# A change to a kernel

A Trainium2 kernel in raw Bass. Each change is traced through the code before it is run; then its result is given, and at the end why.

## The inputs

The reference program's inputs, by name, type and shape:

~~~text
x: float32 [128, 32, 128]
ctx_1024: float32 [128, 257, 128]
mask_1x1xSxS2_ik0: int32 [1, 1, 32, 257]
L0_xattn_Wq: float32 [128, 128]
L0_xattn_bq: float32 [128]
L0_xattn_Wk: float32 [128, 128]
L0_xattn_bk: float32 [128]
L0_xattn_Wv: float32 [128, 128]
L0_xattn_bv: float32 [128]
L0_xattn_Wo: float32 [128, 128]
L0_xattn_bo: float32 [128]
L0_attn_u_w: float32 [128, 384]
L0_attn_u_b: float32 [384]
L0_attn_v_w: float32 [128, 384]
L0_attn_v_b: float32 [384]
L0_attn_o_w: float32 [384, 128]
L0_attn_o_b: float32 [128]
L0_attn_pos_w: float32 [1, 64]
L0_attn_pos_b: float32 [64]
L0_attn_lw0: float32 [64, 64]
L0_attn_lb0: float32 [64]
L0_attn_lw1: float32 [64, 64]
L0_attn_lb1: float32 [64]
L0_attn_lw2: float32 [64, 64]
L0_attn_lb2: float32 [64]
L0_attn_out_w: float32 [64, 384]
L0_attn_out_b: float32 [384]
L0_ffn_gate_weight: float32 [8, 128]
L0_ffn_w_gate: float32 [8, 64, 128]
L0_ffn_w_up: float32 [8, 64, 128]
L0_ffn_w_down: float32 [8, 128, 64]
L0_ffn_ws_gate: float32 [128, 128]
L0_ffn_ws_up: float32 [128, 128]
L0_ffn_ws_down: float32 [128, 128]
L1_xattn_Wq: float32 [128, 128]
L1_xattn_bq: float32 [128]
L1_xattn_Wk: float32 [128, 128]
L1_xattn_bk: float32 [128]
L1_attn_W_in: float32 [512, 128]
L1_attn_conv_w: float32 [256, 1, 4]
L1_attn_conv_b: float32 [256]
L1_attn_W_x: float32 [33, 256]
L1_attn_W_dt: float32 [256, 1]
L1_attn_b_dt: float32 [256]
L1_attn_A_log: float32 [16]
L1_attn_D_param: float32 [256]
L1_attn_W_out: float32 [128, 256]
L1_attn_ln_g: float32 [256]
L1_attn_ln_b: float32 [256]
L1_ffn_P_w: float32 [64, 128]
L1_ffn_U1: float32 [12, 64]
L1_ffn_U2: float32 [12, 64]
L1_ffn_U3: float32 [12, 64]
L1_ffn_W1: float32 [12, 128, 128]
L1_ffn_W2: float32 [12, 128, 128]
L1_ffn_b2: float32 [12, 128]
~~~

## The kernel

This version passes the check below. Parts that the changes do not touch are left out, as marked.

~~~python
import numpy as np
from contextlib import ExitStack
import concourse.bass as bass
import concourse.mybir as mybir
F32 = mybir.dt.float32
BF16 = mybir.dt.bfloat16
I32 = mybir.dt.int32
ALU = mybir.AluOpType
ACT = mybir.ActivationFunctionType
AX = mybir.AxisListType
P = 128
NB, S, D = 128, 32, 128
S2 = 257
BT = P // S
T = NB // BT
BANK = 512
EPS = 1e-5
XH, XD = 16, 8
CH = 4
# ... lines 20 to 24 left out
    def sem(name):
        g.sems.append(nc.alloc_semaphore(f"{prefix}_{name}"))
        return g.sems[-1]
# ... lines 28 to 33 left out
    def sb(name, shape, dt=F32):
        return ctx.enter_context(nc.sbuf_tensor(f"{prefix}_{name}", shape, dt))
# ... lines 36 to 40 left out
        sem = sem_maker(nc, g, "ld")
        x_in, stats_done = sem("x_in"), sem("stats_done")
        block = ctx.enter_context(nc.Block())
        @block.sync
        def _(sp):
            sp.dma_start(g.x[:, :, :], g.dram["x"].rearrange("(t b) s d -> (b s) t d", b=BT)).then_inc(x_in, 16)
            sp.dma_start(g.ident[:, :], g.dram["c_ident"]).then_inc(x_in, 16)
            sp.wait_ge(x_in, 32)
        @block.vector
        def _(dve):
            dve.wait_ge(x_in, 32)
            with dve.Fori(0, T) as t:
                nc.vector.bn_stats(g.bn[:, t, :], g.x[:, t, :]).then_inc(stats_done, 1)
            dve.wait_ge(stats_done, T)
def norm_coefficients(nc, g, act, dve, step, w, width=D):
# ... lines 56 to 73 left out
def stage_cross0(nc, g):
    scale = 1.0 / float(np.sqrt(XD))
    with ExitStack() as ctx:
        sem = sem_maker(nc, g, "x0")
        sb, ps = tensor_makers(nc, ctx, "x0")
        w_qkv = sb("w_qkv", [P, 3, D])
        w_o = sb("w_o", [P, D])
        w_om = sb("w_om", [P, CH, D])
        cols = sb("cols", [P, 3])
# ... lines 83 to 92 left out
        ctx_t = [sb(f"ctx_t{p}", [P, BT * S2]) for p in range(2)]
# ... lines 94 to 97 left out
        kT = [sb(f"kT{p}", [P, BT * S2]) for p in range(2)]
# ... lines 99 to 108 left out
        ctx_last = sb("ctx_last", [P, BT, CH])
        rsum_b = sb("rsum_b", [P, BT * CH, S])
        lnw = sb("lnw", [P, 4, T])
# ... lines 112 to 114 left out
        m_ps = ps("m_ps", [P, BANK])
        w_in, mask_in = sem("w_in"), sem("mask_in")
        ctx_in = [sem(f"ctx_in{p}") for p in range(2)]
        one_ready = sem("one_ready")
        prep_dve, prep_pe, ln_step = sem("prep_dve"), sem("prep_pe"), sem("ln_step")
        xn_ready, xnT_psum, xnT_sb = sem("xn_ready"), sem("xnT_psum"), sem("xnT_sb")
        qT_psum, q_sb, qblk_sb = sem("qT_psum"), sem("q_sb"), sem("qblk_sb")
        k_psum, k_sb = sem("k_psum"), sem("k_sb")
        tails_psum, tails_sb = sem("tails_psum"), sem("tails_sb")
        v_psum, v_sb = sem("v_psum"), sem("v_sb")
# ... lines 125 to 128 left out
        ctx_last_sb, rsum_b_sb = sem("ctx_last_sb"), sem("rsum_b_sb")
        o_done, o_sb, on_sb = sem("o_done"), sem("o_sb"), sem("on_sb")
        biased = sem("biased")
        out_psum, x_sb, stats_sb = sem("out_psum"), sem("x_sb"), sem("stats_sb")
        block = ctx.enter_context(nc.Block())
# ... lines 134 to 146 left out
            def load(t, p):
                sp.dma_start(ctx_t[p][:, :].rearrange("d (b k) -> d b k", b=BT),
                             g.dram["ctxT"][bass.ds(t * BT, BT)].rearrange("b d k -> d b k")).then_inc(ctx_in[p], 16)
# ... lines 150 to 199 left out
        def _(pe):
            mm, tr = nc.tensor.matmul, nc.tensor.transpose
            def fill_xnT(t):
                pe.wait_ge(xn_ready, t + 1)
                tr(m_ps[:, 0:P], xn[:, :], g.ident[:, :]).then_inc(xnT_psum, 1)
            def fill_qT(t):
                pe.wait_ge(xnT_sb, t + 1)
# ... lines 207 to 225 stand in the diff
                    ins = mm(m_ps[:, j * D:(j + 1) * D], ctx_t[p][:, b * S2 + k * P:b * S2 + k * P + P],
                             w_qkv[:, 2, :], start=True, stop=True)
                ins.then_inc(v_psum, 1)
# ... lines 229 to 235 stand in the diff
                    mm(s_ps[u % 2][:, j, 0:S2], qblk[p][:, c * P:(c + 1) * P], kT[p][:, b * S2:(b + 1) * S2],
# ... lines 237 to 248 left out
                ins.then_inc(pT_psum, 1)
# ... lines 250 to 255 stand in the diff
                    for j in range(2):
# ... lines 257 to 279 left out
            def tile(t, p, prev, nxt):
                for u in range(UN):
# ... lines 282 to 289 left out
                        turn(t, p, u - 1)
# ... lines 291 to 296 stand in the diff
                            fill_ptail(1 - p)
                    if u == 1 and prev:
# ... lines 299 to 303 left out
                    if u == 3:
                        if prev:
# ... lines 306 to 311 stand in the diff
                        pe.wait_ge(q_sb, t + 2)
                        fill_k(t + 1, 1 - p, 0)
# ... lines 314 to 320 stand in the diff
            pe.wait_ge(prep_dve, 8)
            mm(m_ps[:, 0:D], bv_b[:, :], w_o[:, :], start=True, stop=True).then_inc(prep_pe, 1)
# ... lines 323 to 332 stand in the diff
            with pe.Fori(0, T // 2 - 1) as i:
# ... lines 334 to 364 left out
            def tile(t, p, prev, nxt):
                for u in range(UN):
                    exps(t, p, u)
                    if u == 1 and prev:
                        copy_o(t - 1)
                    if u in (4, 5) and nxt:
                        copy_k(t + 1, 1 - p, u - 4)
                    if u in (6, 7) and nxt:
                        copy_v(t + 1, 1 - p, u - 6)
# ... lines 374 to 386 left out
        def _(dve):
            vec = nc.vector
            def norm(t):
                vec.tensor_scalar(xn[:, :], g.x[:, t, :], g.rstd[:, bass.ds(t, 1)], g.shift[:, bass.ds(t, 1)],
                                  ALU.mult, ALU.add).then_inc(xn_ready, 1)
# ... lines 392 to 394 left out
            def copy_q(t):
                if not (isinstance(t, int) and t == 0):
                    dve.wait_ge(qblk_sb, t)
                dve.wait_ge(qT_psum, t + 1)
# ... lines 399 to 407 stand in the diff
                dve.wait_ge(scores_psum, t * UN + u + 1)
                vec.tensor_reduce(neg_max[p][:, 2 * u:2 * u + 2], s_ps[u % 2][:, :, 0:S2], AX.X, ALU.max,
# ... lines 410 to 436 left out
            def tile(t, p, prev, nxt):
                if nxt:
                    norm(t + 1)
                for u in range(UN):
# ... lines 441 to 452 left out
                            recip(t - 1, 1 - p)
# ... lines 454 to 469 stand in the diff
            vec.tensor_tensor(w_om[:, :, :], w_o[:, :].unsqueeze(1).to_broadcast([P, CH, D]),
                              headmask[:, :].unsqueeze(2).to_broadcast([P, CH, D]), ALU.mult).then_inc(prep_dve, 1)
# ... lines 472 to 479 left out
            norm(0)
# ... lines 481 to 486 stand in the diff
            with dve.Fori(0, T // 2 - 1) as i:
# ... lines 488 to 497 left out
def split_row(vec, dve, done, base, src, masks, work, out):
    hi, rest, f = work
    n = [base]
    def run(ins):
        ins.then_inc(done, 1)
        n[0] += 1
        dve.wait_ge(done, n[0])
    run(vec.tensor_copy(hi, src))
    run(vec.tensor_tensor(rest, src, hi, ALU.subtract))
    run(vec.tensor_scalar(f, hi, masks[:, 0:1], None, ALU.mult))
    run(vec.tensor_copy(hi, rest))
    run(vec.tensor_tensor(rest, rest, hi, ALU.subtract))
    run(vec.scalar_tensor_tensor(f, hi, masks[:, 1:2], f, ALU.mult, ALU.add))
    run(vec.tensor_copy(hi, rest))
    run(vec.scalar_tensor_tensor(f, hi, masks[:, 2:3], f, ALU.mult, ALU.add))
    run(vec.tensor_copy(out, f))
    return n[0]
E1 = 3 * D
R0 = 64
CB = E1 // P
SRMS_EPS = 1e-8
GAMMA = 0.99
def stage_mixer0(nc, g):
    with ExitStack() as ctx:
        sem = sem_maker(nc, g, "m0")
        sb, ps = tensor_makers(nc, ctx, "m0")
        w_uv = sb("w_uv", [P, 2, E1])
# ... lines 525 to 533 stand in the diff
        cdft = sb("cdft", [S, 3, P])
# ... lines 535 to 543 left out
        lnw = sb("lnw", [P, 4, T])
# ... lines 545 to 548 left out
        gated, gT = sb("gated", [P, E1]), sb("gT", [P, E1])
        m_ps = ps("m_ps", [P, BANK])
        t_ps = ps("t_ps", [P, BANK])
        uv_ps = [ps(f"uv_ps{n}", [P, BANK]) for n in range(2)]
        f_ps = [ps(f"f_ps{n}", [P, BANK]) for n in range(3)]
        y_ps = ps("y_ps", [P, BANK])
        w_in, line, ln_step, ready, bias_step = sem("w_in"), sem("line"), sem("ln_step"), sem("ready"), sem("bias_step")
        xn_ready, xnT_psum, xnT_sb = sem("xn_ready"), sem("xnT_psum"), sem("xnT_sb")
# ... lines 557 to 562 stand in the diff
            return g.dram[name].rearrange("(a n) -> a n", a=1)
        @block.sync
        def _(sp):
            def load(dst, src):
                sp.dma_start(dst, src).then_inc(w_in, 16)
            load(w_uv[:, 0, :], g.dram["L0_attn_u_w"])
            load(w_uv[:, 1, :], g.dram["L0_attn_v_w"])
# ... lines 570 to 576 stand in the diff
            load(cdft[:, :, :], g.dram["c_cdft"])
            load(pos[:, :], g.dram["c_pos"])
            load(pos_w[:, 0, :], g.dram["L0_attn_pos_w"])
            load(pos_w[:, 1, :], row("L0_attn_pos_b"))
            for n in range(3):
                load(lw[:, n, :], g.dram[f"L0_attn_lw{n}"])
            load(lb[:, :, :].rearrange("a n r -> a (n r)"), g.dram["c_lb"])
            load(out_w[:, :], g.dram["L0_attn_out_w"])
            load(out_b[:, :], row("L0_attn_out_b"))
        ROUND = 8
        @block.tensor
# ... lines 588 to 594 stand in the diff
                width = R0 if n < 4 else E1
# ... lines 596 to 598 left out
                mm(m_ps[0:S, 0:width], ones1[:, 0:S], bias, start=False, stop=True).then_inc(line, 1)
# ... lines 600 to 606 left out
            pe.wait_ge(bias_step, 9)
            def turn_xn(t):
                pe.wait_ge(xn_ready, t + 1)
                tr(m_ps[:, 0:P], xn[:, :], g.ident[:, :]).then_inc(xnT_psum, 1)
            def uv(t):
# ... lines 612 to 618 stand in the diff
# ... lines 619 to 631 left out
# ... lines 632 to 639 stand in the diff
                if nxt:
                    turn_xn(t + 1)
                transform(t)
                if nxt:
                    pe.wait_ge(u_sb, t + 1)
                    uv(t + 1)
                if prev:
                    if nxt:
                        pe.wait_ge(xnT_sb, t + 2)
                    project(t - 1)
                back(t)
                turn_gated(t)
# ... lines 652 to 662 left out
        def _(act):
# ... lines 664 to 673 left out
            def copy_gT(t):
                act.wait_ge(gT_psum, t + 1)
                nc.scalar.activation(gT[:, :], t_ps[:, 0:E1], ACT.Copy).then_inc(gT_sb, 1)
# ... lines 677 to 683 left out
# ... lines 684 to 694 stand in the diff
                dve.wait_ge(line, k + 3)
                vec.tensor_scalar(rr[:, n, 1:2], rr[:, n, 0:1], SRMS_EPS, None, ALU.add).then_inc(line, 1)
# ... lines 697 to 703 left out
            vec.tensor_copy(coef[:, :], m_ps[0:S, 0:E1]).then_inc(line, 1)
            dve.wait_ge(line, 4 * ROUND + 3)
            for n in range(3):
# ... lines 707 to 713 stand in the diff
# ... lines 714 to 716 left out
            def products(t):
                dve.wait_ge(sums_psum, t + 1)
                for n in range(3):
                    vec.tensor_tensor(prod[:, n, :], f_ps[n][:, 0:E1], mult[:, n, :], ALU.mult).then_inc(prod_sb, 1)
            def gate(t, p):
                dve.wait_ge(y_psum, t + 1)
# ... lines 723 to 728 stand in the diff
            def tile(t, p, prev, nxt):
                if nxt:
                    copy_xnT(t + 1)
                products(t)
                if nxt and not (isinstance(t, int) and t == T - 2):
                    norm(t + 2)
                if prev:
                    add_out(t - 1)
                gate(t, p)
# ... lines 738 to 750 left out
GT = 4
NG = T // GT
TOK = GT * P
NE, EI = 8, 64
RC = NE * EI // P
# ... lines 756 to 774 left out
    run(vec.tensor_copy(parts[0], hi), last=False)
    run(vec.tensor_tensor(rest, value, hi, ALU.subtract))
    run(vec.tensor_copy(hi, rest))
    run(vec.tensor_copy(parts[1], hi), last=False)
    run(vec.tensor_tensor(parts[2], rest, hi, ALU.subtract))
def stage_experts0(nc, g):
    with ExitStack() as ctx:
        sem = sem_maker(nc, g, "e0")
# ... lines 783 to 789 stand in the diff
        scores = sb("scores", [P, GT, NE + 8 - TOP0])
        r = {"sorted": sb("sorted", [P, GT, 8]), "taken": sb("taken", [P, GT, 8]),
             "marked": sb("marked", [P, GT, NE + 8 - TOP0]), "sel": sb("sel", [P, GT, NE])[:, :, :]}
# ... lines 793 to 799 stand in the diff
        g_ps = [ps(f"g_ps{p}", [P, BANK]) for p in range(2)]
        u_ps = [ps(f"u_ps{p}", [P, BANK]) for p in range(2)]
        w_ps = [ps(f"w_ps{p}", [P, BANK]) for p in range(2)]
        o_ps = ps("o_ps", [P, BANK])
        w_in, ln_step, pads = sem("w_in"), sem("ln_step"), sem("pads")
        xn_ready, xT_psum, xT_sb = sem("xn_ready"), sem("xT_psum"), sem("xT_sb")
        logits_psum, scores_sb, route = sem("logits_psum"), sem("scores_sb"), sem("route")
        wT_psum, wT_sb = sem("wT_psum"), sem("wT_sb")
# ... lines 808 to 810 left out
        N_LOADS = 5
        ROUTE_STEPS = 2 * GT + 13
        block = ctx.enter_context(nc.Block())
        @block.sync
        def _(sp):
            sp.dma_start(w_g[:, :, :].rearrange("p h n -> p (h n)"), g.dram["L0_gate_T"]).then_inc(w_in, 16)
            sp.dma_start(w_u[:, :, :].rearrange("p h n -> p (h n)"), g.dram["L0_up_T"]).then_inc(w_in, 16)
            sp.dma_start(w_d[:, :, :], g.dram["L0_down_T"].rearrange("(h p) n -> p h n", p=P)).then_inc(w_in, 16)
            sp.dma_start(w_r[:, :], g.dram["L0_ffn_gate_weight_T"]).then_inc(w_in, 16)
            sp.dma_start(spread[:, :, :].rearrange("r h n -> r (h n)"), g.dram["c_spread0"]).then_inc(w_in, 16)
# ... lines 821 to 901 left out
        def _(dve):
# ... lines 903 to 911 left out
            def routing(n):
# ... lines 913 to 928 left out
# ... lines 929 to 935 stand in the diff
                wait(dve, down, n * HC + h - 1)
                first = vec.tensor_tensor(hid[b][:, :], gate[b][:, :], u_ps[b][:, :], ALU.mult)
                if h < RC:
                    first.then_inc(mid_sb, 1)
                    dve.wait_ge(mid_sb, n * RC + h + 1)
                    vec.tensor_tensor(hid[b][:, :], hid[b][:, :], w_ps[b][:, :], ALU.mult).then_inc(hid_sb, 1)
# ... lines 942 to 950 left out
            def group(n, p, prev, nxt):
                for h in range(HC):
# ... lines 953 to 962 left out
                    if nxt and h == 4:
# ... lines 964 to 971 stand in the diff
# ... lines 972 to 991 left out
def stage_cross1(nc, g):
    inv = 1.0 / 32.0
    with ExitStack() as ctx:
        sem = sem_maker(nc, g, "x1")
        sb, ps = tensor_makers(nc, ctx, "x1")
        w_q, w_k = sb("w_q", [P, D]), sb("w_k", [P, D])
        cols = sb("cols", [P, 2])
        lnw = sb("lnw", [P, 4, T])
        ctx_t = [sb(f"ctx_t{p}", [P, BT, S2]) for p in range(2)]
# ... lines 1001 to 1012 left out
        w_in, ln_step = sem("w_in"), sem("ln_step")
        ctxT_in, ctx_in = ([sem(f"{n}{p}") for p in range(2)] for n in ("ctxT_in", "ctx_in"))
        xn_ready, xT_psum, xT_sb, q_psum, q_sb = (sem(n) for n in ("xn_ready", "xT_psum", "xT_sb", "q_psum", "q_sb"))
# ... lines 1016 to 1018 left out
        block = ctx.enter_context(nc.Block())
        W_LOADS = 4
# ... lines 1021 to 1095 left out
        def _(act):
            def step(t, p):
                o = 1 - p
                if inside(t + 2):
                    act.wait_ge(q_psum, t + 3)
                    nc.scalar.activation(qT[p][:, :], q_ps[:, 0:P], ACT.Identity, bias=cols[:, 0:1]).then_inc(q_sb, 1)
                if inside(t + 3):
                    act.wait_ge(xT_psum, t + 4)
                    nc.scalar.activation(xnT[o][:, :], x_ps[:, 0:P], ACT.Copy).then_inc(xT_sb, 1)
                if inside(t):
                    act.wait_ge(bias_sb, t + 1)
                    nc.scalar.activation(probs[p][:, :], s_ps[p][:, 0:S2], ACT.Exp, scale=inv, bias=bias[:, p:p + 1],
                                         accum_out=sums[:, p:p + 1]).then_inc(exp_sb, 1)
            norm_coefficients(nc, g, act, None, ln_step, lnw)
            act.wait_ge(w_in, 16 * W_LOADS)
            pipeline(act, step, 3, 0)
# ... lines 1112 to 1149 left out
DI, NS, TAPS = 256, 16, 4
DB = DI // P
# ... lines 1152 to 1156 left out
LN_Q = 4
def stage_scan1(nc, g):
    with ExitStack() as ctx:
        sb = tensor_makers(nc, ctx, "sc")[0]
# ... lines 1161 to 1166 left out
def scan_inputs(nc, g, uz, dt, xd):
    with ExitStack() as ctx:
        sem = sem_maker(nc, g, "si")
        sb, ps = tensor_makers(nc, ctx, "si")
        w_in_T = sb("w_in_T", [P, 2 * DI])
        taps = sb("taps", [P, TAPS, DI])
        w_c = sb("w_c", [P, TAPS, DI])
# ... lines 1174 to 1181 stand in the diff
        u = [sb(f"u{p}", [P, 2 * DI]) for p in range(2)]
        uT = [sb(f"uT{p}", [P, DI]) for p in range(2)]
# ... lines 1184 to 1190 stand in the diff
        block = ctx.enter_context(nc.Block())
        W_LOADS = 7
# ... lines 1193 to 1207 stand in the diff
            def step(t, p):
                if inside(t + 2):
                    pe.wait_ge(xn_ready, t + 3)
                    wait(pe, xT_sb, t + 2)
                    tr(x_ps[:, 0:P], xn[p % 2][:, :], g.ident[:, :]).then_inc(xT_psum, 1)
                if inside(t + 1):
                    pe.wait_ge(xT_sb, t + 2)
                    wait(pe, u_sb, t)
                    out = c_ps[(p + 1) % 2]
# ... lines 1217 to 1223 stand in the diff
                    pe.wait_ge(u_sb, t + 1)
# ... lines 1225 to 1228 left out
                if inside(t - 1):
                    pe.wait_ge(uT_sb, t)
                    wait(pe, xd_sb, t - 1)
# ... lines 1232 to 1238 stand in the diff
            def step(t, p):
# ... lines 1240 to 1242 left out
                    nc.scalar.activation(u[(p + 1) % 2][:, :], c_ps[(p + 1) % 2][:, :], ACT.Silu).then_inc(u_sb, 1)
# ... lines 1244 to 1249 stand in the diff
            for q in range(LN_Q):
# ... lines 1251 to 1261 left out
        def _(pool):
            def keep(t, p):
                pool.wait_ge(u_sb, t + 1)
                pool.sem_inc(waited, 1)
                nc.gpsimd.tensor_copy(uz[:, t, :], u[p][:, :]).then_inc(uz_sb, 1)
            with pool.Fori(0, T // 2) as i:
                keep(i * 2, 0)
                keep(i * 2 + 1, 1)
            pool.wait_ge(uz_sb, T)
        @block.vector
        def _(dve):
            vec = nc.vector
            def step(t, p):
                if inside(t + 3):
                    wait(dve, xT_psum, t + 2)
                    vec.tensor_scalar(xn[(p + 1) % 2][:, :], g.x[:, t + 3, :], g.rstd[:, bass.ds(t + 3, 1)],
                                      g.shift[:, bass.ds(t + 3, 1)], ALU.mult, ALU.add).then_inc(xn_ready, 1)
                if inside(t):
                    dve.wait_ge(uT_psum, t + 1)
                    vec.tensor_copy(uT[p % 2][:, :], u_ps[:, 0:DI]).then_inc(uT_sb, 1)
                if inside(t - 1):
                    dve.wait_ge(xd_psum, t)
                    vec.tensor_copy(xd[:, t - 1, :], d_ps[:, 0:XW]).then_inc(xd_sb, 1)
# ... lines 1285 to 1300 stand in the diff
                dve.wait_ge(ln_sb, q + 1)
                vec.scalar_tensor_tensor(dt[:, s, :], dt[:, s, :], 0.0, soft[:, s, :], ALU.max, ALU.add).then_inc(soft_sb, 1)
                dve.wait_ge(soft_sb, q + 1)
                vec.tensor_scalar(dt[:, s, :], dt[:, s, :], 1e-4, 10.0, ALU.max, ALU.min).then_inc(clip_sb, 1)
            dve.wait_ge(clip_sb, LN_Q)
def scan_states(nc, g, uz, dt, xd):
    with ExitStack() as ctx:
        sem = sem_maker(nc, g, "ss")
        sb, ps = tensor_makers(nc, ctx, "ss")
# ... lines 1310 to 1321 left out
        block = ctx.enter_context(nc.Block())
        @block.sync
        def _(sp):
            sp.dma_start(a[:, :], g.dram["L1_attn_A_log"].rearrange("(a n) -> a n", a=1).to_broadcast([P, NS])).then_inc(a_in, 16)
        @block.gpsimd
        def _(pool):
# ... lines 1328 to 1332 left out
            def add(t, p, q):
# ... lines 1334 to 1475 left out
        def _(pe):
            def unit(t, p, q):
                pe.wait_ge(h_sb, t * NQ + q + 1)
                pe.wait_ge(diag_sb, t * NQ + q + 1)
                if q == 0:
                    wait(pe, y_sb, t - 1)
                for m in range(NH):
                    ins = nc.tensor.matmul(y_ps[p][:, 0:DI], diag[q][:, m, :], h[q][:, m, :],
                                           start=(q == 0 and m == 0), stop=(q == NQ - 1 and m == NH - 1))
                ins.then_inc(y_psum, 1)
            for t in range(2):
                for q in range(NQ):
                    unit(t, t, q)
            with pe.Fori(1, T // 2) as i:
                for p in range(2):
                    for q in range(NQ):
                        unit(i * 2 + p, p, q)
# ... lines 1493 to 1495 left out
        sem = sem_maker(nc, g, "so")
        sb, ps = tensor_makers(nc, ctx, "so")
        ln_g, ln_b, d_p = sb("ln_g", [P, DI]), sb("ln_b", [P, DI]), sb("d_p", [P, DI])
        w_o = sb("w_o", [P, DB, D])
        lnw = sb("lnw", [P, 4, T])
# ... lines 1501 to 1505 left out
        w_in, stats, ln_step = sem("w_in"), sem("stats"), sem("ln_step")
        du_sb, skip_sb, yn_sb, mul_sb, add_sb, v_sb = (sem(n) for n in ("du_sb", "skip_sb", "yn_sb", "mul_sb", "add_sb", "v_sb"))
        vT_psum, vT_sb, o_psum, x_sb, moments = (sem(n) for n in ("vT_psum", "vT_sb", "o_psum", "x_sb", "moments"))
        block = ctx.enter_context(nc.Block())
        W_LOADS = 4
# ... lines 1511 to 1513 left out
        def _(sp):
            for dst, name in ((ln_g, "ln_g"), (ln_b, "ln_b"), (d_p, "D_param")):
                row = g.dram[f"L1_attn_{name}"].rearrange("(a n) -> a n", a=1)
                sp.dma_start(dst[:, :], row.to_broadcast([P, DI])).then_inc(w_in, 16)
            sp.dma_start(w_o[:, :, :], g.dram["L1_attn_W_out_T"].rearrange("(c p) n -> p c n", p=P)).then_inc(w_in, 16)
        @block.gpsimd
        def _(pool):
            def skips(n, p):
                wait(pool, add_sb, n - 1)
                nc.gpsimd.tensor_tensor(skip[p][:, :, :], uz[:, bass.ds(n * LN_Q, LN_Q), 0:DI], every(d_p), ALU.mult).then_inc(du_sb, 1)
                pool.wait_ge(du_sb, n + 1)
                nc.gpsimd.tensor_tensor(skip[p][:, :, :], skip[p][:, :, :], every(ln_b), ALU.add).then_inc(skip_sb, 1)
            pool.wait_ge(w_in, 16 * W_LOADS)
            skips(0, 0)
            skips(1, 1)
            with pool.Fori(1, NGS // 2) as i:
                skips(i * 2, 0)
                skips(i * 2 + 1, 1)
# ... lines 1532 to 1571 left out
        def _(act):
            norm_coefficients(nc, g, act, None, ln_step, lnw, DI)
            def copy(n, p):
                act.wait_ge(vT_psum, n + 1)
                for b in range(2):
                    nc.scalar.activation(vT[p][:, b, :], t_ps[:, b, :], ACT.Copy).then_inc(vT_sb, 1)
            with act.Fori(0, NGS // 2) as i:
                copy(i * 2, 0)
                copy(i * 2 + 1, 1)
# ... lines 1581 to 1610 left out
ME, MA = 12, 64
NR, TOP1 = 3, 3
MC = 2 * ME
def stage_experts1(nc, g):
    with ExitStack() as ctx:
        sem = sem_maker(nc, g, "e1")
# ... lines 1617 to 1624 stand in the diff
        xaT = sb("xaT", [MA, TOK])
# ... lines 1626 to 1629 left out
        ez, total, weight = sb("ez", [P, rows, ME]), sb("total", [P, rows]), sb("weight", [P, GT, NR, ME])
# ... lines 1631 to 1637 stand in the diff
        w_ps = [ps(f"w_ps{p}", [P, BANK]) for p in range(2)]
        h_ps, y_ps, o_ps = ps("h_ps", [P, BANK]), ps("y_ps", [P, BANK]), ps("o_ps", [P, BANK])
        w_in, ln_step, ready = sem("w_in"), sem("ln_step"), sem("ready")
        xn_ready, xT_psum, xT_sb, xa_psum, xa_sb = (sem(n) for n in ("xn_ready", "xT_psum", "xT_sb", "xa_psum", "xa_sb"))
        z_psum, route, exp_sb, waited = (sem(n) for n in ("z_psum", "route", "exp_sb", "waited"))
# ... lines 1643 to 1649 stand in the diff
        @block.sync
# ... lines 1651 to 1661 stand in the diff
            sp.wait_ge(x_out, 16 * NG)
        @block.tensor
        def _(pe):
            mm, tr = nc.tensor.matmul, nc.tensor.transpose
            def turn_x(n):
                pe.wait_ge(xn_ready, n * GT + GT)
# ... lines 1668 to 1685 left out
            def spread_weight(n, p, j):
# ... lines 1687 to 1694 stand in the diff
                if j == 0:
                    wait(pe, h_sb, n)
                mm([h_ps, y_ps][j // ME][:, :], w[:, j, :], scaled[j % 2][:, :], start=(j == 0),
                   stop=(j == ME - 1 or j == MC - 1)).then_inc(product, 1)
            def bias(n, p):
                wait(pe, y_sb, n)
                mm(y_ps[:, :], b2[:, :], w3T[p][:, :], start=True, stop=False).then_inc(b2_done, 1)
# ... lines 1702 to 1766 left out
        def _(dve):
# ... lines 1768 to 1803 left out
# ... lines 1804 to 1810 stand in the diff
                    dve.wait_ge(h_sb, n + 1)
                wait(dve, product, n * MC + j - 1)
                src = xnT[p] if j < ME else hT
                vec.tensor_tensor(scaled[j % 2][:, :], src[:, :], w_ps[j % 2][:, :], ALU.mult).then_inc(scaled_sb, 1)
# ... lines 1815 to 1818 left out
            def group(n, p, prev, nxt):
                for j in range(MC):
# ... lines 1821 to 1829 left out
                    if nxt and j == 15:
# ... lines 1831 to 1841 stand in the diff
# ... lines 1842 to 1851 left out
def build(nc, dram, out):
    with ExitStack() as ctx:
        g = Ctx()
        g.dram = dram
        g.out = out
        g.sems = []
        g.x_mid = nc.dram_tensor("x_mid", (NB, S, D), F32).ap()
        sb = tensor_makers(nc, ctx, "all")[0]
        g.x = sb("x", [P, T, D])
        g.bn = sb("bn", [P, T, 6])
# ... lines 1862 to 1875 left out
def shape_constants():
# ... lines 1877 to 1890 left out
    mults = three(re, re + im, im - re, 1.0) * GAMMA ** np.arange(S)
# ... lines 1892 to 1904 stand in the diff
        "c_headmask16": (p[:, None] // XD == np.arange(XH)).astype(np.float32),
# ... lines 1906 to 1908 left out
def kernel(**inputs):
# ... lines 1910 to 1931 left out
    dram = {k: nc.dram_tensor(k, v.shape, mybir.dt.from_np(v.dtype), kind="ExternalInput").ap()
# ... lines 1933 to 1936 left out
~~~

## The check

Each version is built for the chip and then run in the instruction-level simulator with its race detector on. The run must end, and the outputs must be finite and agree with the reference within bounds. A version can fail by a data race, a semaphore race, a deadlock, NaN or inf, wrong values, a read of memory that it has not written, or a refusal by the build. The simulator fills memory that was never written with NaN and refuses most reads of bytes that still belong to an earlier tile.

## Change 1, to the kernel above

~~~diff
--- before.py
+++ after.py
@@ -207,19 +207,18 @@
                 mm(m_ps[:, P:2 * P], w_qkv[:, 0, :], xnT[:, :], start=True, stop=True).then_inc(qT_psum, 1)
             def fill_k(t, p, n):
                 if n == 0:
-                    pe.wait_ge(ctx_in[p], (t - p) * 8 + 16)
+                    pe.wait_ge(tails_sb, t * 2 + 2)
                 else:
                     pe.wait_ge(k_sb, t * 2 + n)
                 mm(m_ps[:, :], w_qkv[:, 1, :], ctx_t[p][:, n * BANK:(n + 1) * BANK], start=True, stop=True).then_inc(k_psum, 1)
             def fill_tails(t, p):
+                pe.wait_ge(ctx_in[p], (t - p) * 8 + 16)
+                mm(m_ps[:, 2 * P:2 * P + BT], w_qkv[:, 1, :], ctx_t[p][:, 2 * BANK:BT * S2], start=True, stop=True)
+                pe.wait_ge(ctx_last_sb, t + 1)
+                mm(m_ps[0:BT * CH, 3 * P:4 * P], ctx_last[:, :, :], w_qkv[:, 2, :], start=True, stop=True).then_inc(tails_psum, 1)
+            def fill_v(t, p, n):
                 pe.wait_ge(k_sb, t * 2 + 2)
-                mm(m_ps[:, 0:BT], w_qkv[:, 1, :], ctx_t[p][:, 2 * BANK:BT * S2], start=True, stop=True)
-                pe.wait_ge(ctx_last_sb, t + 1)
-                mm(m_ps[0:BT * CH, P:2 * P], ctx_last[:, :, :], w_qkv[:, 2, :], start=True, stop=True).then_inc(tails_psum, 1)
-            def fill_v(t, p, n):
-                if n == 0:
-                    pe.wait_ge(tails_sb, t * 2 + 2)
-                else:
+                if n == 1:
                     pe.wait_ge(v_sb, t * 2 + 1)
                 for j in range(4):
                     b, k = 2 * n + j // 2, j % 2
@@ -229,7 +228,8 @@
             def scores(t, p, u):
                 if u == 0:
                     pe.wait_ge(qblk_sb, t + 1)
-                    pe.wait_ge(v_sb, t * 2 + 2)
+                    pe.wait_ge(tails_sb, t * 2 + 2)
+                    pe.wait_ge(k_sb, t * 2 + 2)
                 b = u // 2
                 for j in range(2):
                     c = b * CH + 2 * (u % 2) + j
@@ -250,6 +250,8 @@
             def attend(t, p, u):
                 pe.wait_ge(pT_sb, t * UN + u + 1)
                 b = u // 2
+                if u == 0:
+                    pe.wait_ge(v_sb, t * 2 + 2)
                 if u == 0 and not (isinstance(t, int) and t == 0):
                     pe.wait_ge(o_sb, t)
                 for k in range(2):
@@ -291,6 +293,7 @@
                     if u >= 2:
                         attend(t, p, u - 2)
                     if u == 0:
+                        pe.wait_ge(v_sb, t * 2 + 2)
                         if nxt:
                             fill_xnT(t + 1)
                         if prev:
@@ -306,6 +309,7 @@
                             fill_out(t - 1)
                         if nxt:
                             fill_qT(t + 1)
+                            fill_tails(t + 1, 1 - p)
                     if u == 4 and nxt:
                         if prev:
                             pe.wait_ge(x_sb, t)
@@ -314,7 +318,6 @@
                     if u == 5 and nxt:
                         fill_k(t + 1, 1 - p, 1)
                     if u == 6 and nxt:
-                        fill_tails(t + 1, 1 - p)
                         fill_v(t + 1, 1 - p, 0)
                     if u == 7 and nxt:
                         fill_v(t + 1, 1 - p, 1)
@@ -323,10 +326,10 @@
             pe.wait_ge(prep_dve, 9)
             fill_xnT(0)
             fill_qT(0)
+            fill_tails(0, 0)
             pe.wait_ge(q_sb, 1)
             fill_k(0, 0, 0)
             fill_k(0, 0, 1)
-            fill_tails(0, 0)
             fill_v(0, 0, 0)
             fill_v(0, 0, 1)
             tile(0, 0, False, True)
@@ -399,9 +402,9 @@
                 vec.tensor_scalar(qT[:, :], m_ps[:, P:2 * P], cols[:, 0:1], None, ALU.add).then_inc(q_sb, 1)
             def copy_tails(t, p):
                 dve.wait_ge(tails_psum, t + 1)
-                vec.tensor_scalar(kT[p][:, 2 * BANK:BT * S2], m_ps[:, 0:BT], cols[:, 1:2], None, ALU.add).then_inc(tails_sb, 1)
+                vec.tensor_scalar(kT[p][:, 2 * BANK:BT * S2], m_ps[:, 2 * P:2 * P + BT], cols[:, 1:2], None, ALU.add).then_inc(tails_sb, 1)
                 vec.tensor_tensor(v_tail[p][0:BT * CH, :].rearrange("r (c e) -> r c e", c=CH),
-                                  m_ps[0:BT * CH, P:2 * P].rearrange("r (c e) -> r c e", c=CH),
+                                  m_ps[0:BT * CH, 3 * P:4 * P].rearrange("r (c e) -> r c e", c=CH),
                                   tailmask[:, 1, :].unsqueeze(2).to_broadcast([BT * CH, CH, S]),
                                   ALU.mult).then_inc(tails_sb, 1)
             def maxes(t, p, u):
@@ -454,16 +457,15 @@
                     if u == 2 and prev:
                         normalise(t - 1)
                     if u == 3:
-                        if nxt and prev:
-                            dve.wait_ge(qT_psum, t + 2)
+                        if nxt:
+                            dve.wait_ge(tails_psum, t + 2)
                         if prev:
                             add_out(t - 1)
                         if nxt:
                             copy_q(t + 1)
+                            copy_tails(t + 1, 1 - p)
                     if u == 5 and prev:
                         moments(t - 1)
-                    if u == 6 and nxt:
-                        copy_tails(t + 1, 1 - p)
             norm_coefficients(nc, g, None, dve, ln_step, lnw)
             dve.wait_ge(w_in, 16 * 12)
             vec.tensor_copy(bv_b[:, :], cols[:, 2:3].to_broadcast([P, P])).then_inc(prep_dve, 1)
@@ -481,6 +483,7 @@
             dve.wait_ge(prep_pe, 1)
             vec.tensor_tensor(out_bias[:, :], m_ps[:, 0:D], bo_b[:, :], ALU.add).then_inc(prep_dve, 1)
             copy_xnT(0)
+            dve.wait_ge(tails_psum, 1)
             copy_q(0)
             copy_tails(0, 0)
             tile(0, 0, False, True)
@@ -525,9 +528,9 @@
         w_o = sb("w_o", [P, CB, D])
         uvb3 = sb("uvb3", [3, 2 * E1])
         b_hi, b_rest, b_f = sb("b_hi", [3, 2 * E1], BF16), sb("b_rest", [3, 2 * E1]), sb("b_f", [3, 2 * E1])
-        uvb = sb("uvb", [3, 2 * E1], BF16)
-        ob = sb("ob", [1, D])
-        ones3, ones1 = sb("ones3", [3, P], BF16), sb("ones1", [1, P])
+        uvb = sb("uvb", [P, 2 * E1], BF16)
+        ob = sb("ob", [P, D])
+        ones, ones1 = sb("ones", [P, P], BF16), sb("ones1", [1, P])
         rowmask = sb("rowmask", [3, 3])
         dft = sb("dft", [P, 3, P])
         idft = sb("idft", [P, 3, P])
@@ -557,6 +560,7 @@
         uv_psum, v_sb, u_sb = sem("uv_psum"), sem("v_sb"), sem("u_sb")
         sums_psum, prod_sb, y_psum, gated_sb = sem("sums_psum"), sem("prod_sb"), sem("y_psum"), sem("gated_sb")
         gT_psum, gT_sb, out_psum, x_sb, stats_sb = sem("gT_psum"), sem("gT_sb"), sem("out_psum"), sem("x_sb"), sem("stats_sb")
+        biased = sem("biased")
         N_LOADS = 19
         block = ctx.enter_context(nc.Block())
         def row(name):
@@ -570,7 +574,7 @@
             load(w_o[:, :, :], g.dram["L0_attn_o_w"].rearrange("(c p) n -> p c n", p=P))
             load(uvb3[:, 0:E1], row("L0_attn_u_b").to_broadcast([3, E1]))
             load(uvb3[:, E1:2 * E1], row("L0_attn_v_b").to_broadcast([3, E1]))
-            load(ob[:, :], row("L0_attn_o_b"))
+            load(ob[:, :], row("L0_attn_o_b").to_broadcast([P, D]))
             load(rowmask[:, :], g.dram["c_rowmask"])
             load(dft[:, :, :], g.dram["c_dft"])
             load(idft[:, :, :], g.dram["c_idft"])
@@ -588,7 +592,7 @@
         def _(pe):
             mm, tr = nc.tensor.matmul, nc.tensor.transpose
             pe.wait_ge(w_in, 16 * N_LOADS)
-            pe.wait_ge(ready, 2)
+            pe.wait_ge(ready, 3)
             for n in range(5):
                 if n:
                     pe.wait_ge(line, n * ROUND)
@@ -612,7 +616,7 @@
                 pe.wait_ge(xnT_sb, t + 1)
                 for n in range(2):
                     mm(uv_ps[n][:, 0:E1], xnT[:, :], w_uv[:, n, :], start=True, stop=False)
-                    ins = mm(uv_ps[n][:, 0:E1], ones3[:, :], uvb[:, n * E1:(n + 1) * E1], start=False, stop=True)
+                    ins = mm(uv_ps[n][:, 0:E1], ones[:, :], uvb[:, n * E1:(n + 1) * E1], start=False, stop=True)
                 ins.then_inc(uv_psum, 1)
             def transform(t):
                 pe.wait_ge(v_sb, t + 1)
@@ -632,8 +636,8 @@
             def project(t):
                 pe.wait_ge(gT_sb, t + 1)
                 for c in range(CB):
-                    mm(m_ps[:, 0:D], gT[:, c * P:(c + 1) * P], w_o[:, c, :], start=(c == 0), stop=False)
-                mm(m_ps[:, 0:D], ones1[:, :], ob[:, :], start=False, stop=True).then_inc(out_psum, 1)
+                    ins = mm(m_ps[:, 0:D], gT[:, c * P:(c + 1) * P], w_o[:, c, :], start=(c == 0), stop=(c == CB - 1))
+                ins.then_inc(out_psum, 1)
             def tile(t, prev, nxt):
                 if prev and not (isinstance(t, int) and t == 1):
                     pe.wait_ge(x_sb, t - 1)
@@ -684,11 +688,18 @@
             silus(T - 1, 1)
             copy_gT(T - 2)
             copy_gT(T - 1)
+        @block.gpsimd
+        def _(pool):
+            pool.wait_ge(w_in, 16 * N_LOADS)
+            with pool.Fori(0, T) as t:
+                pool.wait_ge(xn_ready, t + 1)
+                nc.gpsimd.tensor_tensor(g.x[:, t, :], g.x[:, t, :], ob[:, :], ALU.add).then_inc(biased, 1)
         @block.vector
         def _(dve):
             vec = nc.vector
             vec.memset(ones1[:, :], 1.0).then_inc(ready, 1)
-            vec.memset(ones3[:, :], 1.0).then_inc(ready, 1)
+            vec.memset(ones[:, :], 1.0).then_inc(ready, 1)
+            vec.memset(uvb[:, :], 0.0).then_inc(ready, 1)
             norm_coefficients(nc, g, None, dve, ln_step, lnw)
             for n in range(4):
                 k = n * ROUND
@@ -707,7 +718,8 @@
                 ins = vec.tensor_copy(mult[:, n, :], f_ps[n][:, 0:E1])
             ins.then_inc(line, 1)
             dve.wait_ge(w_in, 16 * N_LOADS)
-            split_row(vec, dve, bias_step, 0, uvb3[:, :], rowmask, (b_hi[:, :], b_rest[:, :], b_f[:, :]), uvb[:, :])
+            dve.wait_ge(ready, 3)
+            split_row(vec, dve, bias_step, 0, uvb3[:, :], rowmask, (b_hi[:, :], b_rest[:, :], b_f[:, :]), uvb[0:3, :])
             def norm(t):
                 vec.tensor_scalar(xn[:, :], g.x[:, t, :], g.rstd[:, bass.ds(t, 1)], g.shift[:, bass.ds(t, 1)],
                                   ALU.mult, ALU.add).then_inc(xn_ready, 1)
@@ -723,6 +735,7 @@
                 vec.tensor_tensor(gated[:, :], u[p][:, :], y_ps[:, 0:E1], ALU.mult).then_inc(gated_sb, 1)
             def add_out(t):
                 dve.wait_ge(out_psum, t + 1)
+                dve.wait_ge(biased, t + 1)
                 vec.tensor_tensor(g.x[:, t, :], g.x[:, t, :], m_ps[:, 0:D], ALU.add).then_inc(x_sb, 1)
                 dve.wait_ge(x_sb, t + 1)
                 vec.bn_stats(g.bn[:, t, :], g.x[:, t, :]).then_inc(stats_sb, 1)
@@ -783,7 +796,7 @@
         sb, ps = tensor_makers(nc, ctx, "e0")
         w_g, w_u, w_d = sb("w_g", [P, HC, P]), sb("w_u", [P, HC, P]), sb("w_d", [P, HC, D])
         w_r = sb("w_r", [P, NE])
-        spread = sb("spread", [3 * NE, RC, P], BF16)
+        spread = sb("spread", [P, RC, P], BF16)
         lnw = sb("lnw", [P, 4, T])
         xn = sb("xn", [P, GT, D])
         xnT = [sb(f"xnT{p}", [P, TOK]) for p in range(2)]
@@ -793,7 +806,7 @@
         total, weight = sb("total", [P, GT]), sb("weight", [P, GT, NE])
         part_hi, part_rest = sb("part_hi", [P, GT, NE], BF16), sb("part_rest", [P, GT, NE])
         parts = sb("parts", [P, GT, 3 * NE])
-        weightT = [sb(f"weightT{p}", [3 * NE, TOK], BF16) for p in range(2)]
+        weightT = [sb(f"weightT{p}", [P, TOK], BF16) for p in range(2)]
         gate = [sb(f"gate{p}", [P, TOK]) for p in range(2)]
         hid = [sb(f"hid{p}", [P, TOK]) for p in range(2)]
         m_ps = ps("m_ps", [P, BANK])
@@ -929,7 +942,7 @@
                 assert done[0] == ROUTE_STEPS
             def copy_weights(n, p):
                 dve.wait_ge(wT_psum, n + 1)
-                vec.tensor_copy(weightT[p][:, :], m_ps[0:3 * NE, :]).then_inc(wT_sb, 1)
+                vec.tensor_copy(weightT[p][0:3 * NE, :], m_ps[0:3 * NE, :]).then_inc(wT_sb, 1)
             def hidden(n, p, h):
                 b = (p + h) % 2
                 dve.wait_ge(gate_sb, n * HC + h + 1)
@@ -964,8 +977,10 @@
                         copy_weights(n + 1, 1 - p)
             vec.memset(scores[:, :, NE:], PAD).then_inc(pads, 1)
             vec.memset(r["taken"][:, :, TOP0:], PAD).then_inc(pads, 1)
+            for p in range(2):
+                vec.memset(weightT[p][:, :], 0.0).then_inc(pads, 1)
             norm_coefficients(nc, g, None, dve, ln_step, lnw)
-            dve.wait_ge(pads, 2)
+            dve.wait_ge(pads, 4)
             norm(0)
             copy_xT(0, 0)
             routing(0)
@@ -1174,8 +1189,8 @@
         w_x = sb("w_x", [P, DB, XW])
         w_dt, b_dt = sb("w_dt", [P, DI]), sb("b_dt", [P, DI])
         cb3, c_rest, c_f = sb("cb3", [3, DI]), sb("c_rest", [3, DI]), sb("c_f", [3, DI])
-        c_hi, cb = sb("c_hi", [3, DI], BF16), sb("cb", [3, DI], BF16)
-        ones3, rowmask = sb("ones3", [3, P], BF16), sb("rowmask", [3, 3])
+        c_hi, cb = sb("c_hi", [3, DI], BF16), sb("cb", [P, DI], BF16)
+        ones, rowmask = sb("ones", [P, P], BF16), sb("rowmask", [3, 3])
         lnw = sb("lnw", [P, 4, T])
         xn = [sb(f"xn{p}", [P, D]) for p in range(2)]
         xnT = [sb(f"xnT{p}", [P, P]) for p in range(TAPS)]
@@ -1184,7 +1199,8 @@
         soft = sb("soft", [P, T, DI])
         x_ps, c_ps, u_ps, d_ps = (ps(n, [P, BANK]) for n in ("x_ps", "c_ps", "u_ps", "d_ps"))
         c_ps = [c_ps, ps("c_ps1", [P, BANK])]
-        x_in, w_in, stats, ln_step, prep = (sem(n) for n in ("x_in", "w_in", "stats", "ln_step", "prep"))
+        x_in = [sem(f"x_in{q}") for q in range(LN_Q)]
+        w_in, stats, ln_step, prep = (sem(n) for n in ("w_in", "stats", "ln_step", "prep"))
         xn_ready, xT_psum, xT_sb, conv_psum, u_sb = (sem(n) for n in ("xn_ready", "xT_psum", "xT_sb", "conv_psum", "u_sb"))
         uz_sb, uT_psum, uT_sb, xd_psum, xd_sb, dt_sb = (sem(n) for n in ("uz_sb", "uT_psum", "uT_sb", "xd_psum", "xd_sb", "dt_sb"))
         waited, abs_sb, exp_sb, ln_sb, soft_sb, clip_sb = (sem(n) for n in ("waited", "abs_sb", "exp_sb", "ln_sb", "soft_sb", "clip_sb"))
@@ -1193,15 +1209,9 @@
         QT = T // LN_Q
         @block.sync
         def _(sp):
-            sp.dma_start(g.x[:, :, :], g.x_mid).then_inc(x_in, 16)
-            sp.dma_start(w_in_T[:, :], g.dram["L1_attn_W_in_T"]).then_inc(w_in, 16)
-            sp.dma_start(taps[:, :, :].rearrange("p k e -> p (k e)"),
-                         g.dram["L1_conv_T"].to_broadcast([P, TAPS * DI])).then_inc(w_in, 16)
-            sp.dma_start(w_x[:, :, :], g.dram["L1_attn_W_x_T"].rearrange("(c p) n -> p c n", p=P)).then_inc(w_in, 16)
-            sp.dma_start(w_dt[:, :], g.dram["L1_attn_W_dt_T"].to_broadcast([P, DI])).then_inc(w_in, 16)
-            sp.dma_start(b_dt[:, :], g.dram["L1_attn_b_dt"].rearrange("(a n) -> a n", a=1).to_broadcast([P, DI])).then_inc(w_in, 16)
-            sp.dma_start(cb3[:, :], g.dram["L1_attn_conv_b"].rearrange("(a n) -> a n", a=1).to_broadcast([3, DI])).then_inc(w_in, 16)
-            sp.dma_start(rowmask[:, :], g.dram["c_rowmask"]).then_inc(w_in, 16)
+            for q in range(LN_Q):
+                t = slice(q * QT, (q + 1) * QT)
+                sp.dma_start(g.x[:, t, :], g.x_mid[:, t, :]).then_inc(x_in[q], 16)
         @block.tensor
         def _(pe):
             mm, tr = nc.tensor.matmul, nc.tensor.transpose
@@ -1217,7 +1227,7 @@
                     for j in range(TAPS):
                         if inside(t + 1 - j):
                             mm(out[:, 0:DI], xnT[(p + 1 - j) % TAPS][:, :], w_c[:, TAPS - 1 - j, :], start=(j == 0), stop=False)
-                    mm(out[:, 0:DI], ones3[:, :], cb[:, :], start=False, stop=True)
+                    mm(out[:, 0:DI], ones[:, :], cb[:, :], start=False, stop=True)
                     mm(out[:, DI:2 * DI], xnT[(p + 1) % TAPS][:, :], w_in_T[:, DI:2 * DI], start=True, stop=True)\
                       .then_inc(conv_psum, 1)
                 if inside(t):
@@ -1232,7 +1242,7 @@
                     for c in range(DB):
                         ins = mm(d_ps[:, 0:XW], uT[(p + 1) % 2][:, c * P:(c + 1) * P], w_x[:, c, :], start=(c == 0), stop=(c == DB - 1))
                     ins.then_inc(xd_psum, 1)
-            pe.wait_ge(prep, TAPS + 1 + 9)
+            pe.wait_ge(prep, TAPS + 2 + 9)
             pipeline(pe, step, 2, 1, TAPS)
         @block.scalar
         def _(act):
@@ -1244,6 +1254,14 @@
                 if inside(t + 2):
                     act.wait_ge(xT_psum, t + 3)
                     nc.scalar.activation(xnT[(p + 2) % TAPS][:, :], x_ps[:, 0:P], ACT.Copy).then_inc(xT_sb, 1)
+            nc.scalar.dma_start(w_in_T[:, :], g.dram["L1_attn_W_in_T"]).then_inc(w_in, 16)
+            nc.scalar.dma_start(taps[:, :, :].rearrange("p k e -> p (k e)"),
+                         g.dram["L1_conv_T"].to_broadcast([P, TAPS * DI])).then_inc(w_in, 16)
+            nc.scalar.dma_start(w_x[:, :, :], g.dram["L1_attn_W_x_T"].rearrange("(c p) n -> p c n", p=P)).then_inc(w_in, 16)
+            nc.scalar.dma_start(w_dt[:, :], g.dram["L1_attn_W_dt_T"].to_broadcast([P, DI])).then_inc(w_in, 16)
+            nc.scalar.dma_start(b_dt[:, :], g.dram["L1_attn_b_dt"].rearrange("(a n) -> a n", a=1).to_broadcast([P, DI])).then_inc(w_in, 16)
+            nc.scalar.dma_start(cb3[:, :], g.dram["L1_attn_conv_b"].rearrange("(a n) -> a n", a=1).to_broadcast([3, DI])).then_inc(w_in, 16)
+            nc.scalar.dma_start(rowmask[:, :], g.dram["c_rowmask"]).then_inc(w_in, 16)
             norm_coefficients(nc, g, act, None, ln_step, lnw)
             pipeline(act, step, 2, 1, TAPS)
             act.wait_ge(dt_sb, T)
@@ -1285,16 +1303,19 @@
                     dve.wait_ge(xd_sb, t)
                     vec.scalar_tensor_tensor(dt[:, t - 1, :], w_dt[:, :], xd[:, t - 1, 0:1], b_dt[:, :],
                                              ALU.mult, ALU.add).then_inc(dt_sb, 1)
-            dve.wait_ge(x_in, 16)
-            with dve.Fori(0, T) as t:
-                vec.bn_stats(g.bn[:, t, :], g.x[:, t, :]).then_inc(stats, 1)
-            dve.wait_ge(stats, T)
-            norm_coefficients(nc, g, None, dve, ln_step, lnw)
+            vec.memset(ones[:, :], 1.0).then_inc(prep, 1)
+            vec.memset(cb[:, :], 0.0).then_inc(prep, 1)
             dve.wait_ge(w_in, 16 * W_LOADS)
             for k in range(TAPS):
                 vec.tensor_tensor(w_c[:, k, :], w_in_T[:, 0:DI], taps[:, k, :], ALU.mult).then_inc(prep, 1)
-            vec.memset(ones3[:, :], 1.0).then_inc(prep, 1)
-            split_row(vec, dve, prep, TAPS + 1, cb3[:, :], rowmask, (c_hi[:, :], c_rest[:, :], c_f[:, :]), cb[:, :])
+            dve.wait_ge(prep, 2)
+            split_row(vec, dve, prep, TAPS + 2, cb3[:, :], rowmask, (c_hi[:, :], c_rest[:, :], c_f[:, :]), cb[0:3, :])
+            for q in range(LN_Q):
+                dve.wait_ge(x_in[q], 16)
+                with dve.Fori(q * QT, (q + 1) * QT) as t:
+                    vec.bn_stats(g.bn[:, t, :], g.x[:, t, :]).then_inc(stats, 1)
+            dve.wait_ge(stats, T)
+            norm_coefficients(nc, g, None, dve, ln_step, lnw)
             pipeline(dve, step, 3, 1, TAPS)
             for q in range(LN_Q):
                 s = slice(q * QT, (q + 1) * QT)
@@ -1617,8 +1638,8 @@
         sb, ps = tensor_makers(nc, ctx, "e1")
         w_a, w_z = sb("w_a", [P, MA]), sb("w_z", [MA, NR * ME])
         w = sb("w", [P, MC, P])
-        b2 = sb("b2", [ME, D])
-        spread = sb("spread", [100, ME, P], BF16)
+        b2 = sb("b2", [P, D])
+        spread = sb("spread", [P, MC, P], BF16)
         lnw = sb("lnw", [P, 4, T])
         xn = sb("xn", [P, GT, D])
         xnT = [sb(f"xnT{p}", [P, TOK]) for p in range(2)]
@@ -1631,7 +1652,7 @@
         part_hi, part_rest = sb("part_hi", [P, GT, 2, ME], BF16), sb("part_rest", [P, GT, 2, ME])
         parts = sb("parts", [P, GT, 2, 64])
         wT = [sb(f"wT{p}", [P, TOK], BF16) for p in range(2)]
-        w3T = [sb(f"w3T{p}", [ME, TOK]) for p in range(2)]
+        w3T = [sb(f"w3T{p}", [P, TOK]) for p in range(2)]
         scaled = [sb(f"scaled{p}", [P, TOK]) for p in range(2)]
         hT, yT = sb("hT", [P, TOK]), sb("yT", [P, TOK])
         m_ps, n_ps = ps("m_ps", [P, BANK]), ps("n_ps", [P, BANK])
@@ -1643,7 +1664,7 @@
         wT_psum, wT_sb = sem("wT_psum"), sem("wT_sb")
         w_psum, scaled_sb, product, h_sb, y_sb = (sem(n) for n in ("w_psum", "scaled_sb", "product", "h_sb", "y_sb"))
         b2_done, o_psum, x_sb, x_out = (sem(n) for n in ("b2_done", "o_psum", "x_sb", "x_out"))
-        W_LOADS = 7
+        W_LOADS = 6
         TOP_STEPS = 2 * rows + 3
         ROUTE_STEPS = TOP_STEPS + 1 + 4 + 6
         block = ctx.enter_context(nc.Block())
@@ -1651,11 +1672,11 @@
         def _(sp):
             sp.dma_start(w_a[:, :], g.dram["L1_ffn_P_w_T"]).then_inc(w_in, 16)
             sp.dma_start(w_z[:, :], g.dram["L1_U_T"]).then_inc(w_in, 16)
-            sp.dma_start(spread[0:3 * ME, :, :].rearrange("r e n -> r (e n)"), g.dram["c_spread1"]).then_inc(w_in, 16)
-            sp.dma_start(spread[64:64 + 3 * ME, :, :].rearrange("r e n -> r (e n)"), g.dram["c_spread1"]).then_inc(w_in, 16)
+            sp.dma_start(spread[:, :, :].rearrange("r e n -> r (e n)"), g.dram["c_spread1"]).then_inc(w_in, 16)
             sp.dma_start(w[:, 0:ME, :], g.dram["L1_W1_T"]).then_inc(w_in, 16)
             sp.dma_start(w[:, ME:MC, :], g.dram["L1_W2_T"]).then_inc(w_in, 16)
-            sp.dma_start(b2[:, :], g.dram["L1_ffn_b2"]).then_inc(w_in, 16)
+            sp.wait_ge(ready, 1)
+            sp.dma_start(b2[0:ME, :], g.dram["L1_ffn_b2"]).then_inc(w_in, 16)
             with sp.Fori(0, NG) as n:
                 sp.wait_ge(x_sb, n + 1)
                 sp.dma_start(g.out[:, bass.ds(n * GT, GT), :], g.x[:, bass.ds(n * GT, GT), :]).then_inc(x_out, 16)
@@ -1687,8 +1708,7 @@
                 if j == 0:
                     pe.wait_ge(wT_sb, n * 2 + 2)
                 wait(pe, scaled_sb, n * MC + j - 1)
-                q = 64 * (j // ME)
-                mm(w_ps[j % 2][:, :], spread[q:q + 3 * ME, j % ME, :], wT[p][q:q + 3 * ME, :], start=True, stop=True)\
+                mm(w_ps[j % 2][:, :], spread[:, j, :], wT[p][:, :], start=True, stop=True)\
                   .then_inc(w_psum, 1)
             def expert(n, j):
                 pe.wait_ge(scaled_sb, n * MC + j + 1)
@@ -1804,7 +1824,7 @@
             def copy_weights(n, p):
                 dve.wait_ge(wT_psum, n + 1)
                 vec.tensor_copy(wT[p][:, :], m_ps[:, :]).then_inc(wT_sb, 1)
-                vec.tensor_copy(w3T[p][:, :], n_ps[0:ME, :]).then_inc(wT_sb, 1)
+                vec.tensor_copy(w3T[p][0:ME, :], n_ps[0:ME, :]).then_inc(wT_sb, 1)
             def scale(n, p, j):
                 dve.wait_ge(w_psum, n * MC + j + 1)
                 if j == ME:
@@ -1831,11 +1851,13 @@
                         routing_weights(n + 1)
                     if nxt and j == 20:
                         copy_weights(n + 1, 1 - p)
+            for rows128 in (b2, w3T[0], w3T[1]):
+                vec.memset(rows128[:, :], 0.0).then_inc(ready, 1)
             vec.memset(z[:, :, ME:], PAD).then_inc(ready, 1)
             vec.memset(r["taken"][:, :, TOP1:], PAD).then_inc(ready, 1)
             vec.memset(parts[:, :, :, :], 0.0).then_inc(ready, 1)
             norm_coefficients(nc, g, None, dve, ln_step, lnw)
-            dve.wait_ge(ready, 3)
+            dve.wait_ge(ready, 6)
             norm(0)
             copy_xT(0, 0)
             routing_top(0)
@@ -1892,13 +1914,17 @@
     backs = three(re + im, -re, im, -0.5) / S
     eye = np.eye(BT)
     bfloat16 = np.dtype("bfloat16")
+    spread0, spread1 = np.zeros((P, RC * P)), np.zeros((P, MC * P))
+    spread0[0:3 * NE] = np.tile(np.repeat(np.eye(NE), EI, axis=1), (3, 1))
+    for n in range(2):
+        spread1[64 * n:64 * n + 3 * ME, n * ME * P:(n + 1) * ME * P] = np.tile(np.repeat(np.eye(ME), P, axis=1), (3, 1))
     return {
         "c_dft": np.einsum("ab,mkn->anmbk", eye, sums).reshape(P, 3, P).astype(np.float32),
         "c_idft": np.einsum("ab,mkn->akmbn", eye, backs).reshape(P, 3, P).astype(np.float32),
         "c_cdft": np.tile(mults.transpose(2, 0, 1)[:, :, None, :], (1, 1, BT, 1)).reshape(S, 3, P).astype(np.float32),
         "c_pos": np.arange(S, dtype=np.float32)[None, :],
-        "c_spread0": np.tile(np.repeat(np.eye(NE), EI, axis=1), (3, 1)).astype(bfloat16),
-        "c_spread1": np.tile(np.repeat(np.eye(ME), P, axis=1), (3, 1)).astype(bfloat16),
+        "c_spread0": spread0.astype(bfloat16),
+        "c_spread1": spread1.astype(bfloat16),
         "c_rowmask": np.eye(3, dtype=np.float32),
         "c_ident": np.eye(P, dtype=np.float32),
         "c_headmask": (p[:, None] // XD % CH == np.arange(CH)).astype(np.float32),
~~~

### Trace

1. Hunks in order.
- cross0 `fill_k`, `fill_tails`, `fill_v`: tail outputs move to `m_ps[:, 256:260]` and `m_ps[0:16, 384:512]`; waits on `ctx_in`, `tails_sb`, `k_sb`, `v_sb` are redistributed.
- `scores`, `attend`, PE `tile`: the `v_sb` wait leaves `scores` for `attend` (u=0) and the u=0 branch; `fill_tails` moves from u=6 to u=3, and ahead of `fill_k` in the prologue.
- DVE `copy_tails`: new columns, called at u=3 behind a `tails_psum` wait; the same wait in the prologue.
- mixer0: `uvb`, `ob`, `ones` grow to 128 partitions; semaphore `biased`; `ready` 2→3; the bias matmul leaves `project`; a new GpSimd loop adds `ob` to `g.x`.
- experts0: `spread`, `weightT` at 128 partitions; `pads` 2→4.
- scan_inputs: `cb`, `ones` at 128; four `x_in` semaphores; weight DMAs on the ACT queue; `prep` 14→15; DVE prologue reordered.
- experts1: `b2`, `w3T`, `spread` padded; `W_LOADS` 7→6; `ready` 3→6.
- constants: zero-padded `c_spread0`, `c_spread1`.

2. cross0, bank `m_ps` at u=3. PE issues `fill_out(t-1)`, `fill_qT(t+1)` (columns 128:256), then two tail matmuls (256:260, 384:512). Can DVE read the bank while PE writes it? The Trainium skill, "PSUM — Partial Sum Buffer", states that different addresses in one bank and quadrant still collide, and that matmuls start and complete in program order. DVE runs `dve.wait_ge(tails_psum, t + 2)` before `add_out`, `copy_q` and `copy_tails`. The increment sits on the last tail matmul. Values: prologue 1, tile 0 waits 2, tile 15 waits 17, tile 30 waits 32. Tile 31 has `nxt` false and no tail matmul. Both tail matmuls are `start=True, stop=True`, so nothing accumulates on cleared bits. The wait closes it.

3. Next PE write, `fill_k(t+1, 1-p, 0)` over all 512 columns. Readers to be finished: `add_out` (`x_sb >= t`), `copy_q` (`q_sb >= t+2`), both `copy_tails` instructions (`tails_sb >= 2(t+1)+2`; tile 0 waits 4 after prologue 2 plus 2). All three waits are printed.

4. Removed waits. `ctx_in[p]` left `fill_k`; it is now first in `fill_tails`, which precedes `fill_k` on the PE queue. t=0 waits 16, t=1 (p=1) 16, t=2 32, t=31 256, one DMA of 16 per use. `fill_v` lost `tails_sb` and gained `k_sb >= 2t+2`, which orders it after ACT's second `copy_k`. The `v_sb` wait that `scores` carried also guarded `fill_xnT(t+1)` against `copy_v`; `pe.wait_ge(v_sb, t * 2 + 2)` at the head of the u=0 branch replaces it. `scores` reads `kT[p]` behind `k_sb` and `tails_sb`. Each removed wait has a successor.

5. Earlier writes by `copy_tails(t+1, 1-p)` into `kT[1-p]` and `v_tail[1-p]`. Their last readers are PE instructions of tile t-1, finished by u=1 of tile t as far as the printed `prev` branches go. These precede the tail matmul that raises `tails_psum` to t+2, so that same wait orders the overwrite.

6. Does the earlier `pe.wait_ge(ctx_last_sb, t + 1)` close a cycle? `copy_q` now stands behind `tails_psum`, which stands behind `ctx_last_sb`. If the producer of `ctx_last` first waited on `q_sb`, the engines would hang at t=0. The lines that write `ctx_last` are left out; the printed lines show no such cycle.

7. mixer0. `ready` gets three memset increments; PE and DVE wait for 3, so `uvb[0:3, :]` is written after its zero fill. The matmul `ones[:, :]` × `uvb[:, n*E1:(n+1)*E1]` is bf16 with K=128 on both sides; rows 3..127 add 1×0. `project` ends its group at c=2 and increments `out_psum` there. The GpSimd add has SBUF operands only. It reads `ob` after `w_in >= 304` (still 19 loads) and rewrites `g.x[:, t, :]` after `xn_ready >= t+1`, raised by the `norm(t)` that reads those bytes. `add_out(t)` waits `biased >= t+1`: 1 at t=0, 32 at t=31. Successive GpSimd instructions touch different t. The sum x + ob + projection equals the old one up to rounding.

8. experts0. `c_spread0` is [128, 4×128] and the tile is [128, 4, 128]. `weightT` rows 24..127 are zeroed; `dve.wait_ge(pads, 4)` (2+2 memsets) precedes the first `copy_weights`. The matmul that reads both is left out; both operands now have 128 fully written rows.

9. scan_inputs counts. Two memsets plus four `w_c` products give 6 = `TAPS + 2`. `split_row` has nine `run` calls, waits 7..15, and PE waits 4+2+9 = 15. `cb[0:3, :]` is written after waits beyond `prep >= 2`, so after the zero fill. Seven ACT DMAs give 112 = `16 * W_LOADS`; destinations and sources are unchanged, so no cast appears. The Trainium skill, "DMA: Bandwidth & Descriptors", states that a DMA issued from ACT is HWDGE like one from SP, and that DMAs in flight need separate semaphores for partial waits. Each quarter has its own: QT=8, slices 0:8 to 24:32 of [128, 32, 128] on both sides, `x_in[q] >= 16` before its eight `bn_stats`, total `stats` 32. PE reads `w_in_T` and `w_x` behind `prep >= 15`, which DVE raises only after its `w_in` wait. ACT issues its DMAs before `norm_coefficients`, so DVE's `w_in` wait does not depend on `ln_step`.

10. experts1, `b2`. The memset of `b2` is the first increment of `ready`; `sp.wait_ge(ready, 1)` precedes the DMA into `b2[0:ME, :]`. Could another increment meet it? All six printed increments come from DVE, whose queue the PSUM page calls strict FIFO, and the `b2` memset is first. The memsets need no load, so SP is released. Loads: `w_a`, `w_z`, `spread`, two of `w`, `b2` = 6. `ready >= 6` precedes the copy into `w3T[p][0:12, :]`.

11. `spread[:, j, :]` × `wT[p][:, :]`. For j=0..11 the ones are in rows 0:36, columns j×128; for j=12..23 in rows 64:100, columns 1536 + (j-12)×128. This is the old `q = 64 * (j // ME)` selection. Rows 36:64 and 100:128 of `wT` are newly read: `vec.tensor_copy(wT[p][:, :], m_ps[:, :])` writes all 128 rows, from `parts` of 2×64 columns zeroed by its memset. Finite values times zero add nothing. SBUF growth is 3 KiB per partition in `spread`; the other tiles grow only in partitions.

12. Weighing. No printed line yields a race, a miscount or an unwritten read. The one open item is step 6, a possible deadlock resting on lines left out. The riskiest new access is DVE's read of `m_ps` at u=3 beside the moved tail matmuls, closed by `dve.wait_ge(tails_psum, t + 2)`. The forecast is that this version passes.

Verdict before the run: it passes the check (chance of passing: 68 in 100).

### Result

The version passed the check.

## Why change 1 passed

A near version failed with a data race:

~~~text
PsumBankConflict: PSUM bank conflict (core 0): DVE READ(x0_m_ps) and the earlier PE WRITE(x0_m_ps) both use PSUM bank 7, partitions 0-31, and nothing orders them: the earlier instruction is PE instruction #4 and engine DVE is only synchronized with PE instructions through #3.
Prior Instruction I-232 :  PE Matmult wait:S[x0_ctx_in0]>=16 out=[dt.float32@x0_m_ps_set+256:[[512, 128], [1, 4]]] in=[dt.float32@x0_ctx_t0_set+1024:[[1028, 128], [1, 4]], dt.float32@x0_w_qkv_set+128:[[384, 128], [1, 128]]] start_tensor_calc=True stop_tensor_calc=True tile_size=(128, 128) tile_position=(0, 0) 
[cut]
~~~

From that version to this one:

~~~diff
--- before.py
+++ after.py
@@ -458,5 +458,5 @@
                         normalise(t - 1)
                     if u == 3:
-                        if nxt and prev:
+                        if nxt:
                             dve.wait_ge(tails_psum, t + 2)
                         if prev:
@@ -484,4 +484,5 @@
             vec.tensor_tensor(out_bias[:, :], m_ps[:, 0:D], bo_b[:, :], ALU.add).then_inc(prep_dve, 1)
             copy_xnT(0)
+            dve.wait_ge(tails_psum, 1)
             copy_q(0)
             copy_tails(0, 0)
~~~

The tightest place is PSUM bank `m_ps` in `stage_cross0`. The change puts `fill_tails` directly behind `fill_qT` on the PE queue, so two more matmuls write the bank after `qT_psum` has risen. `copy_q` waits on PE only through `dve.wait_ge(qT_psum, t + 1)`. In the kernel before the change the next PE write was `fill_k`, held by `pe.wait_ge(q_sb, ...)`; the tail matmuls have no such wait. The Trainium skill, "PSUM — Partial Sum Buffer", states that two engines in one bank and quadrant collide even at different addresses.

The near version lacked `dve.wait_ge(tails_psum, 1)`. Its message names I-232, which waits `x0_ctx_in0>=16` and writes `m_ps` at +256 over 4 columns: the first matmul of `fill_tails(0, 0)`, PE #4. DVE was synchronized through #3, by count the `fill_qT(0)` matmul. The message does not print the DVE reader. The printed prologue has one read of `m_ps` between the `qT_psum` wait and the `tails_psum` wait of `copy_tails`: that of `copy_q(0)`, on columns 128:256, disjoint from 256:260.

`tails_psum` rises on the second tail matmul, and matmuls complete in program order, so the wait covers both. Widening `if nxt and prev:` to `if nxt:` gives tile 0 its wait for 2 before `copy_q(1)`; that gap alone is not run. The pass is a simulator result and settles nothing about the chip.

The trace in hindsight. Step 2 decided it: it named the bank collision at disjoint columns and gave the `tails_psum` values 1 for the prologue and 2 for tile 0, the two waits that the near version lacked. Step 6 left a deadlock through `ctx_last_sb` open; the run ended, so no such cycle arose in the simulator. Step 5 rested on left-out lines for the last readers of `kT[1-p]` and `v_tail[1-p]`, step 8 on the left-out matmul over `spread` and `weightT`, and step 11 on the left-out transposes from `parts` into `m_ps`. The race detector and the output comparison raised nothing at those places.

To carry over. When a matmul moves earlier into a PSUM bank that another engine reads, check that every reader of that bank and quadrant, at any columns, is ordered after the last matmul that can be issued ahead of it. Run the prologue and tile 0 by hand, because a guard such as `prev` skips the wait in tile 0, and the prologue stands outside `tile` and needs a wait of its own.
